# A change to a kernel

A Trainium2 kernel in raw Bass. Each change is traced through the code before it is run; then its result is given, and at the end why.

## The inputs

From the reference program:

~~~python
kernel_name = 'mk_flamingo_gated_d1_seqx_r8_a9c8e6'
~~~

The reference program's inputs, by name, type and shape:

~~~text
x: float32 [16, 128, 256]
ctx_2048: float32 [16, 128, 256]
g_xattn: float32 [1]
g_ffn: float32 [1]
L0_xattn_Wq: float32 [256, 256]
L0_xattn_Wk: float32 [256, 256]
L0_xattn_Wv: float32 [256, 256]
L0_ffn_wq_gate: int32 [704, 256]
L0_ffn_s_gate: float32 [704]
L0_ffn_wq_up: int32 [704, 256]
L0_ffn_s_up: float32 [704]
L0_ffn_wq_down: int32 [256, 704]
L0_ffn_s_down: float32 [256]
~~~

## The kernel

This version passes the check below. Parts that the changes do not touch are left out, as marked.

~~~python
from contextlib import ExitStack
import concourse.bass as bass
from concourse import mybir
ALU = mybir.AluOpType
ACT = mybir.ActivationFunctionType
AX = mybir.AxisListType
F32 = mybir.dt.float32
F32R = mybir.dt.float32r
F16 = mybir.dt.float16
I32 = mybir.dt.int32
P = 128
HD = 8
LN_EPS = 1e-5
RMS_EPS = 1e-6
ZERO_POINT = 128.0
MID_SCALE = 0.375 ** 0.2
START_SCALE = (0.375 * MID_SCALE) ** 0.2
START_BITS = 1594644007.0
RSQRT_STEPS = 9
F32R_INTEGERS = 4096.0
BLOCK = 32
SLOTW = HD + 1
HEADS_PER_OCTET = 8
LOOP = False
def build_program(nc, x, ctx, g_xattn, g_ffn, Wq, Wk, Wv, wq_gate, s_gate, wq_up, s_up, wq_down, s_down, out):
    B, S, D = x.shape
    HID = wq_gate.shape[0]
    H = D // HD
    KC = D // P
    NJ = -(-HID // P)
    LAST = HID - (NJ - 1) * P
    PAIRS = B // 2
    OCTETS = H // HEADS_PER_OCTET
    GROUPS = H // 4
    TOK = 2 * S
    assert S == P and D == 2 * P and H == 32 and B % 2 == 0 and NJ == 6
    def rows(j):
        return P if j < NJ - 1 else LAST
    def place(n):
        region, i, quadrant = (n // 12, n % 12 // 4, n % 4) if n < 24 else (2, (n - 24) // 4, n % 4)
        head = 12 * region + 3 * quadrant + i if region < 2 else 24 + 2 * quadrant + i
        return head, region, quadrant, i
    TASKS = ["turn0", "ffn3", "ffn4", "out0", "stackq0", "stackk0", "qk0", "v0", "ffn5", "y0",
             "turn1", "turn2", "y1", "out1", "stackq1", "stackk1", "qk1", "v1", "ffn0", "ffn1", "ffn2"]
    PREP = {"ffn3": 0, "ffn4": 1, "ffn5": 2, "y0": 3, "turn2": 4, "y1": 5, "ffn0": 6, "ffn1": 7, "ffn2": 8}
    NBANK = 3
    def exists(p, task):
        if task in PREP and p == 0:
            return True
        if task in ("ffn3", "ffn4", "ffn5", "y0", "y1"):
            return 0 <= p - 2 < PAIRS
        if task in ("turn2", "ffn0", "ffn1", "ffn2"):
            return 0 <= p - 1 < PAIRS
        b = 2 * p + int(task[-1])
        ahead = {"out": -1, "sta": 1, "v": 1, "v0": 1, "v1": 1, "tur": 2, "qk0": 2, "qk1": 2}[task[:3]]
        return 0 <= b + ahead < B
    FIRST, FIRST_STEADY, LAST_STEADY = -2, 2, PAIRS - 2
    def use(p, task):
        pos = TASKS.index(task)
        q = p if isinstance(p, int) else FIRST_STEADY
        n = sum(exists(i, t) for i in range(FIRST, q + 1) for k, t in enumerate(TASKS)
                if k % NBANK == pos % NBANK and (i < q or k <= pos))
        return pos % NBANK, n if isinstance(p, int) else n + len(TASKS) // NBANK * (p - FIRST_STEADY)
    def since(v, least):
        return v >= least if isinstance(v, int) else True
    with ExitStack() as stack:
        def sb(name, shape, dt=F32):
            return stack.enter_context(nc.sbuf_tensor(name, shape, dt))
        def sem(name):
            return stack.enter_context(nc.semaphore(name))
        x_all = sb("x_all", [P, B, D])
        ctx_sb = sb("ctx_sb", [P, 2, D])
# ... lines 73 to 92 left out
        ident16 = sb("ident16", [P, P], F16)
        stats = sb("stats", [P, 2, 6])
        mean_var = sb("mean_var", [P, 2, 2])
        xn = sb("xn", [P, 2, D])
        x1n = sb("x1n", [P, 2, D])
# ... lines 98 to 126 left out
        y_sb = sb("y_sb", [P, 2, D])
        score_ps = [stack.enter_context(nc.psum_tensor(f"score_ps{i}", [P, HEADS_PER_OCTET, P], F32)) for i in range(2)]
        pv_ps = stack.enter_context(nc.psum_tensor("pv_ps", [P, 512], F32))
        bank = [stack.enter_context(nc.psum_tensor(f"bank{i}", [P, 512], F32)) for i in range(NBANK)]
# ... lines 131 to 147 left out
        w_max_steps = sem("w_max_steps")
        w_max_turned = sem("w_max_turned")
# ... lines 150 to 157 left out
        stats_ready = sem("stats_ready")
        mean_ready = sem("mean_ready")
        xn_ready = sem("xn_ready")
        stats2_ready = sem("stats2_ready")
        mean2_ready = sem("mean2_ready")
# ... lines 163 to 189 left out
        result_ready = sem("result_ready")
        def tile_of(b):
            if isinstance(b, int):
                return x_all[:, b, :]
            return x_all[:, bass.ds(b, 1), :].rearrange("p a d -> p (a d)")
        def dram_tile(t, b):
            if isinstance(b, int):
                return t[b]
            return t[bass.ds(b, 1)].rearrange("a s d -> (a s) d")
        def head_view(n, part):
            per, first, count = ((3, 0, 8), (2, 24, 4))[part]
            return bass.AP(v_blocks, (n * H + first) * BLOCK,
                           [[2 * H * BLOCK, P], [per * BLOCK, count], [BLOCK + SLOTW, per], [1, HD]])
        def run(eng, iteration, first=FIRST):
            for p in range(first, FIRST_STEADY):
                iteration(p)
            if LOOP:
                with eng.Fori(FIRST_STEADY, LAST_STEADY + 1) as p:
                    iteration(p)
            else:
                for p in range(FIRST_STEADY, LAST_STEADY + 1):
                    iteration(p)
            for p in range(LAST_STEADY + 1, PAIRS + 2):
                iteration(p)
        def here(p, task):
            return exists(p, task) if isinstance(p, int) else True
        def has_tile(p, b):
            return 0 <= b < B if isinstance(p, int) else True
        block = stack.enter_context(nc.Block())
        @block.sync
        def _(sp):
            sp.dma_start(w_raw[:, 0, :, :], Wq.rearrange("(c p) d -> p c d", p=P)).then_inc(w_loaded, 16)
            for c, w in enumerate((Wk, Wv)):
                both = w.rearrange("(p two) d -> p two d", two=2)
                sp.dma_start(w_raw[:, 1:3, c, :], both).then_inc(w_loaded, 16)
            sp.dma_start(x_all[:, 0, :], x[0]).then_inc(x_loaded[0], 16)
            sp.dma_start(ctx_sb[:, 0, :], ctx[0]).then_inc(ctx_loaded[0], 16)
            sp.dma_start(x_all[:, 1, :], x[1]).then_inc(x_loaded[1], 16)
            sp.dma_start(ctx_sb[:, 1, :], ctx[1]).then_inc(ctx_loaded[1], 16)
            sp.dma_start(gates[:, 0:1], g_xattn.rearrange("(a d) -> a d", a=1).to_broadcast([P, 1])).then_inc(small_loaded, 16)
            sp.dma_start(gates[:, 1:2], g_ffn.rearrange("(a d) -> a d", a=1).to_broadcast([P, 1])).then_inc(small_loaded, 16)
            sp.dma_start(down_scale[:], s_down.rearrange("(a d) -> a d", a=1).to_broadcast([P, D])).then_inc(small_loaded, 16)
            full = (NJ - 1) * P
            for k, s in enumerate((s_gate, s_up)):
                with nc.allow_non_contiguous_dma(reason="704 scales, one to a partition"):
                    sp.dma_start(scales[:, k, 0:NJ - 1], s[0:full].rearrange("(j p) -> p j", p=P)).then_inc(small_loaded, 16)
                sp.dma_start(scales[0:LAST, k, NJ - 1:NJ], s[full:HID].rearrange("(p j) -> p j", j=1)).then_inc(small_loaded, 16)
            for k, w in enumerate((wq_gate, wq_up)):
                sp.dma_start(gu_int[:, k, 0:NJ - 1, :], w[0:full, :].rearrange("(j p) d -> p j d", p=P)).then_inc(ffn_w_loaded, 16)
                sp.dma_start(gu_int[0:LAST, k, NJ - 1, :], w[full:HID, :]).then_inc(ffn_w_loaded, 16)
            sp.dma_start(dn_int[:], wq_down.rearrange("(c p) h -> p c h", p=P)).then_inc(ffn_w_loaded, 16)
            sp.dma_start(x_all[:, 2:B, :], x[2:B].rearrange("b p d -> p b d")).then_inc(x_loaded[2], 16)
            def iteration(p):
                for e in range(2):
                    b = 2 * p + e
                    if has_tile(p, b + 1):
                        n = 1 - e
                        k, m = use(p, f"stackk{e}")
                        sp.wait_ge(drained[k], m)
                        if not since(b, 1):
                            sp.wait_ge(km_zeroed, 1)
                        for j in range(4):
                            sp.dma_start(k_masked[BLOCK * j:BLOCK * (j + 1), n, j, :, :],
                                         k_stack[BLOCK * j:BLOCK * (j + 1), n, :, :]).then_inc(km_loaded[n], 16)
                    if has_tile(p, b + 2) and has_tile(p, b + 4):
                        sp.wait_ge(ctx_turned, b + 3)
                        sp.dma_start(ctx_sb[:, e, :], dram_tile(ctx, b + 4)).then_inc(ctx_loaded[e], 16)
                    if e == 0 and (not isinstance(p, int) or p >= 2):
                        for k in range(2):
                            done = 2 * (p - 2) + k
                            sp.wait_ge(result_ready, done + 1)
                            sp.dma_start(dram_tile(out, done), tile_of(done)).then_inc(stored, 16)
            for p in range(FIRST, FIRST_STEADY):
                iteration(p)
            if LOOP:
                with sp.Fori(FIRST_STEADY, PAIRS - 2) as p:
                    iteration(p)
            else:
                for p in range(FIRST_STEADY, PAIRS - 2):
                    iteration(p)
            for p in range(PAIRS - 2, PAIRS + 2):
                iteration(p)
            sp.wait_ge(stored, 16 * B)
        @block.gpsimd
        def _(pool):
            nc.gpsimd.memset(ident[:], 0.0).then_inc(ident_zeroed, 1)
            pool.wait_ge(ident_zeroed, 1)
            nc.gpsimd.affine_select(out=ident[:], in_=ident[:], compare_op=ALU.not_equal, fill=1.0, base=0,
                                    pattern=[[-1, P]], channel_multiplier=1).then_inc(ident_ready, 1)
            pool.wait_ge(ident_ready, 1)
            nc.gpsimd.tensor_copy(ident16[:], ident[:]).then_inc(ident16_ready, 1)
            nc.gpsimd.memset(k_masked[:].bitcast(F32), 0.0).then_inc(km_zeroed, 1)
            nc.gpsimd.memset(v_blocks[:], 0.0).then_inc(v_zeroed, 1)
            pool.wait_ge(v_zeroed, 1)
            for e in range(2):
                v = v_blocks[:, e, 0:24 * BLOCK].rearrange("p (t c) -> p t c", c=3 * BLOCK)
                for i in range(3):
                    nc.gpsimd.memset(v[:, :, i * (BLOCK + SLOTW) + HD:i * (BLOCK + SLOTW) + HD + 1], 1.0)
                w = v_blocks[:, e, 24 * BLOCK:].rearrange("p (t c) -> p t c", c=2 * BLOCK)
                for i in range(2):
                    nc.gpsimd.memset(w[:, :, i * (BLOCK + SLOTW) + HD:i * (BLOCK + SLOTW) + HD + 1], 1.0)
                last = nc.gpsimd.memset(w[:, :, 3 * SLOTW - 1:3 * SLOTW], 1.0)
            last.then_inc(v_ready_ones, 1)
            def split_qk(p, e):
                b = 2 * p + e
                if not has_tile(p, b + 2):
                    return
                pool.wait_ge(qk_hi_ready, b + 3)
                nc.gpsimd.tensor_tensor(qk_parts[:, :, 1, :], qk_unit[:], qk_parts[:, :, 0, :],
                                        ALU.subtract).then_inc(qk_lo_ready, 1)
            def split_hidden(p, q, j):
                n = NJ * (p - q) + j
                pool.wait_ge(h_hi_ready, n + 1)
                r = rows(j)
                nc.gpsimd.tensor_tensor(h_lo[0:r, j, :], hidden[0:r, j % 2, :], h_hi[0:r, j, :].bitcast(F32),
                                        ALU.subtract).then_inc(h_lo_ready, 1)
            def add_attention(p, e):
                b = 2 * p + e - 1
                if has_tile(p, b):
                    k, n = use(p, f"out{e}")
                    pool.wait_ge(drained[k], n)
                    nc.gpsimd.tensor_tensor(tile_of(b), tile_of(b), attn[:], ALU.add).then_inc(x1_ready, 1)
            def add_y(p, e):
                done = 2 * (p - 2) + e
                k, n = use(p, f"y{e}")
                pool.wait_ge(drained[k], n)
                nc.gpsimd.tensor_tensor(y_sb[:, e, :], y_sb[:, e, :], down_scale[:], ALU.mult).then_inc(y_scaled, 1)
                pool.wait_ge(y_scaled, done + 1)
                nc.gpsimd.tensor_tensor(tile_of(done), tile_of(done), y_sb[:, e, :], ALU.add).then_inc(result_ready, 1)
            def real(p, task):
                return here(p, task) and not (isinstance(p, int) and p == 0)
            def iteration(p):
                if real(p, "ffn3"):
                    split_hidden(p, 2, 3)
                    split_hidden(p, 2, 4)
                add_attention(p, 0)
                if real(p, "ffn5"):
                    split_hidden(p, 2, 5)
                split_qk(p, 0)
                if real(p, "y0"):
                    add_y(p, 0)
                    add_y(p, 1)
                add_attention(p, 1)
                if real(p, "ffn0"):
                    split_hidden(p, 1, 0)
                split_qk(p, 1)
                if real(p, "ffn0"):
                    split_hidden(p, 1, 1)
                    split_hidden(p, 1, 2)
            run(pool, iteration)
        @block.scalar
        def _(act):
            for m in range(3):
                act.wait_ge(w_turned, m + 1)
                nc.scalar.copy(w_hi[:, :, m * D:(m + 1) * D],
                               score_ps[m % 2][:, 0:4, :].rearrange("p (k a) n -> p k (a n)", k=KC)
                               ).then_inc(w_hi_ready, 1)
            act.wait_ge(small_loaded, 16 * 7)
            nc.scalar.activation(tanh_gates[:], gates[:], ACT.Tanh).then_inc(tanh_ready, 1)
            def exp_octet(p, e, t):
                b = 2 * p + e
                o = OCTETS * b + t
                if not has_tile(p, b):
                    return
                act.wait_ge(scores_ready, o + 1)
                if since(o, 2):
                    act.wait_ge(pv_done, o - 1)
                nc.scalar.activation(probs[:, t % 2, :], score_ps[t % 2][:].rearrange("p h n -> p (h n)"),
                                     ACT.Exp, scale=float(HD) ** 0.5).then_inc(probs_ready, 1)
            def drain_pv(p, e):
                b = 2 * p + e
                if has_tile(p, b - 1):
                    act.wait_ge(pv_done, OCTETS * b)
                    nc.scalar.copy(o_turned[:, 1 - e, :], pv_ps[:, 0:3 * P]).then_inc(o_turned_ready, 1)
            def drain_v(p, e):
# ... lines 365 to 368 left out
                k, m = use(p, f"v{e}")
                act.wait_ge(filled[k], m)
                if not since(b, 0):
                    act.wait_ge(v_ready_ones, 1)
                src = bank[k][:, 0:24 * HD].rearrange("p (t i d) -> p t i d", i=3, d=HD)
                nc.scalar.copy(head_view(n, 0), src)
                src = bank[k][:, 24 * HD:D].rearrange("p (t i d) -> p t i d", i=2, d=HD)
                nc.scalar.copy(head_view(n, 1), src).then_inc(drained[k], 1)
            def turn_hi(p, e):
                b = 2 * p + e
                if has_tile(p, b + 2):
                    k, m = use(p, f"turn{e}")
                    act.wait_ge(filled[k], m)
                    nc.scalar.copy(xc_hi[:, e, :, :].rearrange("p a n -> p (a n)"), bank[k][:]).then_inc(xc_hi_ready, 1)
            def stack_keys(p, e):
                b = 2 * p + e
                if has_tile(p, b + 1):
                    k, m = use(p, f"stackk{e}")
                    act.wait_ge(filled[k], m)
                    nc.scalar.copy(k_stack[:, 1 - e, :, :].rearrange("p g n -> p (g n)"),
                                   bank[k][:].bitcast(F16)).then_inc(drained[k], 1)
            def square(p, e):
                b = 2 * p + e
                if has_tile(p, b + 2):
                    k, m = use(p, f"qk{e}")
                    act.wait_ge(filled[k], m)
                    if since(b, -1):
                        act.wait_ge(sums_ready, b + 2)
                    nc.scalar.activation(squares[:], bank[k][:], ACT.Square).then_inc(squares_ready, 1)
                    if since(b, -1):
                        act.wait_ge(unit_ready, b + 2)
                    nc.scalar.copy(qk_raw[:].rearrange("p h d -> p (h d)"), bank[k][:]).then_inc(drained[k], 1)
            def normalize(p, e):
                b = 2 * p + e + 3
                if has_tile(p, b):
                    act.wait_ge(norm_bias_ready, b + 1)
                    nc.scalar.activation(xn[:, 1 - e, :], tile_of(b), ACT.Identity, bias=norm_bias[:, 0:1],
                                         scale=root_y[:, 2 * H:2 * H + 1]).then_inc(xn_ready, 1)
            def normalize2(p, e):
                b = 2 * p + e - 1
                if has_tile(p, b):
                    act.wait_ge(norm_bias_ready, b + 5)
                    nc.scalar.activation(x1n[:, 1 - e, :], tile_of(b), ACT.Identity, bias=norm_bias[:, 1:2],
                                         scale=root_y[:, 2 * H + 1:2 * H + 2]).then_inc(x1n_ready, 1)
            def drain_y(p, e):
                task = f"y{e}"
                if not here(p, task):
                    return
                k, m = use(p, task)
                if isinstance(p, int) and p == 0:
                    prep(task, k, m)
                    return
                done = 2 * (p - 2) + e
                act.wait_ge(filled[k], m)
                if since(done, 2):
                    act.wait_ge(result_ready, done - 1)
                nc.scalar.copy(y_sb[:, e, :], bank[k][:, 0:D]).then_inc(drained[k], 1)
            def tanh_chunk(p, q, j):
                task = f"ffn{j}"
                if not here(p, task):
                    return
                k, m = use(p, task)
                if isinstance(p, int) and p == 0:
                    prep(task, k, m)
                    return
                n = NJ * (p - q) + j
                act.wait_ge(filled[k], m)
                if since(n, 2):
                    act.wait_ge(silu2_ready, n - 1)
                r = rows(j)
                nc.scalar.activation(tanh_g[0:r, j % 2, :], bank[k][0:r, 0:TOK], ACT.Tanh,
                                     scale=half_gate[0:r, j:j + 1]).then_inc(tanh_g_ready, 1)
            def prep(task, k, m):
                part = PREP[task]
                act.wait_ge(filled[k], m)
                if part < NJ:
                    nc.scalar.copy(gu_hi[:, part, :, :, 0:rows(part)],
# ... lines 446 to 452 left out
            def turn2_hi(p):
                if not here(p, "turn2"):
                    return
                k, m = use(p, "turn2")
                if isinstance(p, int) and p == 0:
                    prep("turn2", k, m)
                    return
                act.wait_ge(filled[k], m)
                nc.scalar.copy(x2_hi[:].rearrange("p c n -> p (c n)"), bank[k][:]).then_inc(x2_hi_ready, 1)
            def iteration(p):
                first = isinstance(p, int) and p == 0
                if first:
                    act.wait_ge(scale_steps, 2)
                exp_octet(p, 0, 0)
                drain_pv(p, 0)
                turn_hi(p, 0)
                tanh_chunk(p, 2, 3)
                tanh_chunk(p, 2, 4)
                exp_octet(p, 0, 1)
                stack_keys(p, 0)
                square(p, 0)
                exp_octet(p, 0, 2)
                drain_v(p, 0)
                tanh_chunk(p, 2, 5)
                exp_octet(p, 0, 3)
                normalize2(p, 0)
                normalize(p, 0)
                drain_y(p, 0)
                exp_octet(p, 1, 0)
                drain_pv(p, 1)
                turn_hi(p, 1)
                turn2_hi(p)
                drain_y(p, 1)
                exp_octet(p, 1, 1)
                stack_keys(p, 1)
                square(p, 1)
                exp_octet(p, 1, 2)
                drain_v(p, 1)
                tanh_chunk(p, 1, 0)
                exp_octet(p, 1, 3)
                normalize2(p, 1)
                normalize(p, 1)
                tanh_chunk(p, 1, 1)
                tanh_chunk(p, 1, 2)
            run(act, iteration)
        @block.vector
        def _(dve):
            nc.vector.memset(mean_var[:], 1.0)
            nc.vector.memset(root_in[:], 1.0)
            nc.vector.memset(weight_max[:], 0.0)
            for m in range(3):
                dve.wait_ge(w_hi_ready, m + 1)
                nc.vector.tensor_tensor(w_lo[:, :, m * D:(m + 1) * D],
                                        score_ps[m % 2][:, 0:4, :].rearrange("p (k a) n -> p k (a n)", k=KC),
                                        w_hi[:, :, m * D:(m + 1) * D].bitcast(F32), ALU.subtract).then_inc(w_lo_ready, 1)
            def statistics(p, e):
                b = 2 * p + e + 3
                if not has_tile(p, b):
                    return
                if isinstance(b, int) and b <= 2:
                    dve.wait_ge(x_loaded[b], 16)
                nc.vector.bn_stats(stats[:, 0, :], tile_of(b)).then_inc(stats_ready, 1)
            def mean(p, e):
                b = 2 * p + e + 3
                if has_tile(p, b):
                    dve.wait_ge(stats_ready, b + 1)
                    nc.vector.bn_aggr(mean_var[:, 0, :], stats[:, 0, :]).then_inc(mean_ready, 1)
            def mean2(p, e):
                b = 2 * p + e - 1
                if has_tile(p, b):
                    dve.wait_ge(stats2_ready, b + 1)
                    nc.vector.bn_aggr(mean_var[:, 1, :], stats[:, 1, :]).then_inc(mean2_ready, 1)
            def has_roots(p, b):
                return -3 <= b <= B if isinstance(p, int) else True
            def root_inputs(p, e):
                b = 2 * p + e
                if not has_roots(p, b):
                    return
                if has_tile(p, b + 2):
                    dve.wait_ge(sums_ready, b + 3)
                    nc.vector.tensor_scalar(root_in[:, 0:2 * H], sums[:], HD * RMS_EPS, None, ALU.add)
                if has_tile(p, b + 3):
                    dve.wait_ge(mean_ready, b + 4)
                if has_tile(p, b - 1):
                    dve.wait_ge(mean2_ready, b)
                nc.vector.tensor_scalar(root_in[:, 2 * H:], mean_var[:, :, 1], LN_EPS, None,
                                        ALU.add).then_inc(root_in_ready, 1)
            def root(p, e, first, last):
                b = 2 * p + e
                if not has_roots(p, b):
                    return
                for step in range(first, last):
                    if step == 0:
                        dve.wait_ge(root_in_ready, b + 4)
                        if since(b, -2):
                            dve.wait_ge(xn_ready, min(b + 3, B) if isinstance(b, int) else b + 3)
                        if since(b, 2):
                            dve.wait_ge(x1n_ready, b - 1)
                        bits = nc.vector.tensor_scalar(root_y[:].bitcast(I32), root_in[:].bitcast(I32), -0.5, START_BITS, ALU.mult, ALU.add)
                        bits.then_inc(root_steps, 1)
                        continue
                    dve.wait_ge(root_steps, RSQRT_STEPS * (b + 3) + step)
                    scale = START_SCALE if step <= 4 else MID_SCALE
                    k = (step - 1) % 4
                    if k == 0:
                        ins = nc.vector.tensor_tensor(root_xy[:], root_in[:], root_y[:], ALU.mult)
                    elif k == 1:
                        ins = nc.vector.tensor_tensor(root_v[:], root_xy[:], root_y[:], ALU.mult)
                    elif k == 2:
                        ins = nc.vector.scalar_tensor_tensor(out=root_p[:], in0=root_v[:], scalar=-10 / 3 * scale ** 2,
                                                             in1=root_v[:], op0=ALU.add, op1=ALU.mult)
                    else:
                        ins = nc.vector.scalar_tensor_tensor(out=root_y[:], in0=root_p[:], scalar=5 * scale ** 4,
                                                             in1=root_y[:], op0=ALU.add, op1=ALU.mult)
                    ins.then_inc(root_steps, 1)
            def bias(p, e):
                b = 2 * p + e
                if has_roots(p, b):
                    dve.wait_ge(root_steps, RSQRT_STEPS * (b + 4))
                    nc.vector.scalar_tensor_tensor(out=norm_bias[:], in0=mean_var[:, :, 0], scalar=-1.0, in1=root_y[:, 2 * H:],
                                                   op0=ALU.mult, op1=ALU.mult).then_inc(norm_bias_ready, 1)
            def turn_lo(p, e):
                b = 2 * p + e
                if has_tile(p, b + 2):
                    k, m = use(p, f"turn{e}")
                    dve.wait_ge(filled[k], m)
                    dve.wait_ge(xc_hi_ready, b + 3)
                    nc.vector.tensor_tensor(xc_lo[:, e, :, :].rearrange("p a n -> p (a n)"), bank[k][:],
                                            xc_hi[:, e, :, :].rearrange("p a n -> p (a n)").bitcast(F32),
                                            ALU.subtract).then_inc(drained[k], 1)
            def sum_squares(p, e):
                b = 2 * p + e
                if has_tile(p, b + 2):
                    dve.wait_ge(squares_ready, b + 3)
                    nc.vector.tensor_reduce(sums[:], squares[:].rearrange("p (h d) -> p h d", d=HD), AX.X,
                                            ALU.add).then_inc(sums_ready, 1)
            def qk_norm(p, e):
# ... lines 590 to 594 left out
                dve.wait_ge(drained[k], m)
                if since(b, -1):
                    dve.wait_ge(qk_lo_ready, b + 2)
                nc.vector.tensor_tensor(qk_unit[:], qk_raw[:],
                                        root_y[:, 0:2 * H].unsqueeze(2).to_broadcast([P, 2 * H, HD]),
                                        ALU.mult).then_inc(unit_ready, 1)
            def qk_upper(p, e):
                b = 2 * p + e
                if not has_tile(p, b + 2):
                    return
                dve.wait_ge(unit_ready, b + 3)
                if since(b, -1):
                    k, m = use(p, f"stackk{e}")
                    dve.wait_ge(filled[k], m)
                nc.vector.tensor_copy(qk_parts[:, :, 0, :], qk_unit[:]).then_inc(qk_hi_ready, 1)
            def qk_double(p, e):
                b = 2 * p + e
                if not has_tile(p, b + 1):
                    return
                dve.wait_ge(qk_lo_ready, b + 2)
                words = qk_parts[:].rearrange("p h a d -> p h (a d)").bitcast(F32)
                W = HD // 2
                nc.vector.tensor_copy(words[:, 0:H, 2 * W:4 * W], words[:, 0:H, 0:2 * W])
                nc.vector.tensor_copy(words[:, H:2 * H, 2 * W:3 * W], words[:, H:2 * H, W:2 * W])
                nc.vector.tensor_copy(words[:, H:2 * H, 3 * W:4 * W], words[:, H:2 * H, 0:W]).then_inc(qk_parts_ready, 1)
            def stack_queries(p, e):
                b = 2 * p + e
                if has_tile(p, b + 1):
                    k, m = use(p, f"stackq{e}")
                    dve.wait_ge(filled[k], m)
                    nc.vector.tensor_copy(q_stack[:, 1 - e, :, :].rearrange("p g n -> p (g n)"),
                                          bank[k][:].bitcast(F16)).then_inc(drained[k], 1)
            def out_reciprocal(p, e):
                b = 2 * p + e - 1
                if has_tile(p, b):
                    k, m = use(p, f"out{e}")
                    dve.wait_ge(filled[k], m)
                    nc.vector.reciprocal(inv_den[:], out_slots(k)[:, :, :, HD]).then_inc(inv_den_ready, 1)
            def out_slots(k):
                blocks = bank[k][:, 0:3 * P].rearrange("p (t c) -> p t c", c=BLOCK)
                return blocks[:, :, 0:3 * SLOTW].rearrange("p t (i c) -> p t i c", c=SLOTW)
            def gate_reciprocal(p, e):
                b = 2 * p + e - 1
                if has_tile(p, b):
                    dve.wait_ge(inv_den_ready, b + 1)
                    nc.vector.tensor_scalar(gated_inv[:], inv_den[:], tanh_gates[:, 0:1], None,
                                            ALU.mult).then_inc(gated_inv_ready, 1)
            def out_divide(p, e):
                b = 2 * p + e - 1
                if not has_tile(p, b):
                    return
                k, m = use(p, f"out{e}")
                dve.wait_ge(gated_inv_ready, b + 1)
                if since(b, 1):
                    dve.wait_ge(x1_ready, b)
                for t0, t1, per, h0 in ((0, 8, 3, 0), (8, 12, 2, 24)):
                    dst = attn[:, h0 * HD:(h0 + (t1 - t0) * per) * HD].rearrange("p (t i d) -> p t i d", i=per, d=HD)
                    last = nc.vector.tensor_tensor(dst, out_slots(k)[:, t0:t1, 0:per, 0:HD],
                                                   gated_inv[:, t0:t1, 0:per].unsqueeze(3).to_broadcast([P, t1 - t0, per, HD]),
                                                   ALU.mult)
                last.then_inc(drained[k], 1)
            def statistics2(p, e):
                b = 2 * p + e - 1
                if has_tile(p, b):
                    dve.wait_ge(x1_ready, b + 1)
                    nc.vector.bn_stats(stats[:, 1, :], tile_of(b)).then_inc(stats2_ready, 1)
            def gate(p, q, j):
                task = f"ffn{j}"
                if not here(p, task):
                    return
                k, m = use(p, task)
                if isinstance(p, int) and p == 0:
                    prep(task, k, m)
                    return
                n = NJ * (p - q) + j
                r = rows(j)
                if isinstance(n, int) and n == 0:
                    dve.wait_ge(scale_steps, 5)
                dve.wait_ge(tanh_g_ready, n + 1)
                nc.vector.scalar_tensor_tensor(out=silu2[0:r, j % 2, :], in0=tanh_g[0:r, j % 2, :], scalar=1.0,
                                               in1=bank[k][0:r, 0:TOK], op0=ALU.add, op1=ALU.mult).then_inc(silu2_ready, 1)
            def up(p, q, j):
                task = f"ffn{j}"
                if not here(p, task) or isinstance(p, int) and p == 0:
                    return
                k, m = use(p, task)
                n = NJ * (p - q) + j
                r = rows(j)
                dve.wait_ge(silu2_ready, n + 1)
                if since(n, 2):
                    dve.wait_ge(h_lo_ready, n - 1)
                nc.vector.scalar_tensor_tensor(out=hidden[0:r, j % 2, :], in0=silu2[0:r, j % 2, :], scalar=scales[0:r, 2, j:j + 1],
                                               in1=bank[k][0:r, TOK:2 * TOK], op0=ALU.mult, op1=ALU.mult).then_inc(drained[k], 1)
            def upper(p, q, j):
                task = f"ffn{j}"
                if not here(p, task) or isinstance(p, int) and p == 0:
                    return
                k, m = use(p, task)
                r = rows(j)
                dve.wait_ge(drained[k], m)
                nc.vector.tensor_copy(h_hi[0:r, j, :], hidden[0:r, j % 2, :]).then_inc(h_hi_ready, 1)
# ... lines 696 to 710 left out
            def turn2_lo(p):
                if not here(p, "turn2"):
                    return
                k, m = use(p, "turn2")
                if isinstance(p, int) and p == 0:
                    prep("turn2", k, m)
                    return
                dve.wait_ge(filled[k], m)
                dve.wait_ge(x2_hi_ready, p)
                nc.vector.tensor_tensor(x2_lo[:].rearrange("p c n -> p (c n)"), bank[k][:],
                                        x2_hi[:].rearrange("p c n -> p (c n)").bitcast(F32),
                                        ALU.subtract).then_inc(drained[k], 1)
            def prep_y(p, e):
                if isinstance(p, int) and p == 0:
                    prep(f"y{e}", *use(p, f"y{e}"))
# ... lines 726 to 741 left out
            def widest_weight():
                dve.wait_ge(w_converted, 1)
                nc.vector.tensor_reduce(weight_max[:, 0:1], gu_raw[:, :, 0:NJ - 1, :], AX.XYZ, ALU.max, apply_absolute_value=True)
                nc.vector.tensor_reduce(weight_max[0:LAST, 1:2], gu_raw[0:LAST, :, NJ - 1, :], AX.XY, ALU.max, apply_absolute_value=True)
                nc.vector.tensor_reduce(weight_max[:, 2:3], dn_raw[:], AX.XY, ALU.max, apply_absolute_value=True).then_inc(w_max_steps, 1)
                dve.wait_ge(w_max_steps, 1)
                nc.vector.tensor_reduce(weight_max[:, 3:4], weight_max[:, 0:3], AX.X, ALU.max).then_inc(w_max_steps, 1)
                dve.wait_ge(w_max_turned, 1)
                nc.vector.tensor_reduce(wide_max[:], pv_ps[0:1, 0:P], AX.X, ALU.max).then_inc(w_max_steps, 1)
                dve.wait_ge(w_max_steps, 3)
                nc.vector.tensor_scalar(wide[:], wide_max[:], F32R_INTEGERS, None, ALU.is_gt).then_inc(w_max_steps, 1)
            def roots(p, e, q, j):
                root_inputs(p, e)
                root(p, e, 0, 1)
                gate(p, q, j)
                root(p, e, 1, 2)
                up(p, q, j)
                root(p, e, 2, 3)
                upper(p, q, j)
                root(p, e, 3, 9)
                bias(p, e)
                qk_norm(p, e)
                qk_upper(p, e)
            def iteration(p):
                turn_lo(p, 0)
                qk_double(p, 0)
                gate(p, 2, 3)
                statistics(p, 0)
                up(p, 2, 3)
                mean(p, 0)
                gate(p, 2, 4)
                upper(p, 2, 3)
                up(p, 2, 4)
                out_reciprocal(p, 0)
                upper(p, 2, 4)
                gate_reciprocal(p, 0)
                stack_queries(p, 0)
                out_divide(p, 0)
                sum_squares(p, 0)
                statistics2(p, 0)
                mean2(p, 0)
                roots(p, 0, 2, 5)
                prep_y(p, 0)
                turn_lo(p, 1)
                qk_double(p, 1)
                turn2_lo(p)
                statistics(p, 1)
                prep_y(p, 1)
                mean(p, 1)
                out_reciprocal(p, 1)
                gate_reciprocal(p, 1)
                stack_queries(p, 1)
                out_divide(p, 1)
                sum_squares(p, 1)
                statistics2(p, 1)
                mean2(p, 1)
                roots(p, 1, 1, 0)
                gate(p, 1, 1)
                up(p, 1, 1)
                gate(p, 1, 2)
                upper(p, 1, 1)
                up(p, 1, 2)
                upper(p, 1, 2)
                if isinstance(p, int) and p == -1:
                    scale_setup()
                    convert_weights()
                    widest_weight()
            run(dve, iteration)
        @block.tensor
        def _(pe):
            pe.wait_ge(ident_ready, 1)
# ... lines 813 to 820 left out
            def claim(p, task):
                k, m = use(p, task)
                if since(m, 2):
                    pe.wait_ge(drained[k], m - 1)
                return k
            def scores(p, e, t):
                b = 2 * p + e
                if not has_tile(p, b):
                    return
                o = OCTETS * b + t
                if t == 0:
                    k, m = use(p, "stackq0") if e else use(p - 1, "stackq1")
                    pe.wait_ge(drained[k], m)
                    pe.wait_ge(km_loaded[e], 64 * (p + 1))
                if isinstance(o, int) and o == 0:
                    pe.wait_ge(w_lo_ready, 3)
                if since(o, 2):
                    pe.wait_ge(probs_ready, o - 1)
                for s in range(HEADS_PER_OCTET):
                    h = place(HEADS_PER_OCTET * t + s)[0]
                    last = nc.tensor.matmul(score_ps[t % 2][:, s, :], k_masked[:, e, h % 4, h // 4, :],
                                            q_stack[:, e, h // 4, :], start=True, stop=True)
                last.then_inc(scores_ready, 1)
            def weigh(p, e, t):
                b = 2 * p + e
                o = OCTETS * b + t - 1
                e, t = (e, t - 1) if t else (1 - e, OCTETS - 1)
                b = b if t < OCTETS - 1 else b - 1
                if not has_tile(p, b):
                    return
                pe.wait_ge(probs_ready, o + 1)
                if t == 0:
                    pe.wait_ge(v_ready_of(p, b, e)[0], v_ready_of(p, b, e)[1])
                    if since(b, 1):
                        pe.wait_ge(o_turned_ready, b)
                for s in range(HEADS_PER_OCTET):
                    h, region, quadrant, i = place(HEADS_PER_OCTET * t + s)
                    last = nc.tensor.matmul(pv_ps[BLOCK * quadrant:BLOCK * (quadrant + 1), region * P:(region + 1) * P],
                                            v_blocks[:, e, h * BLOCK:(h + 1) * BLOCK],
                                            probs[:, t % 2, s * P:(s + 1) * P],
                                            start=(i == 0), stop=(i == (2 if region < 2 else 1)),
                                            tile_position=(0, BLOCK * quadrant))
                last.then_inc(pv_done, 1)
            def v_ready_of(p, b, e):
                if e == 0:
                    k, m = use(p - 1, "v1")
                    return drained[k], m
                k, m = use(p, "v0")
                return drained[k], m
            def turn(p, e):
                b = 2 * p + e
                if not has_tile(p, b + 2):
                    return
                k = claim(p, f"turn{e}")
                pe.wait_ge(ctx_loaded[e], 16 * (p + 2))
                for c in range(KC):
                    last = nc.tensor.transpose(bank[k][:, (KC + c) * P:(KC + c + 1) * P], ctx_sb[:, e, c * P:(c + 1) * P], ident[:])
                last.then_inc(ctx_turned, 1)
                pe.wait_ge(xn_ready, b + 3)
                for c in range(KC):
                    last = nc.tensor.transpose(bank[k][:, c * P:(c + 1) * P], xn[:, e, c * P:(c + 1) * P], ident[:])
                last.then_inc(filled[k], 1)
# ... lines 883 to 890 left out
            def queries_keys(p, e):
                b = 2 * p + e
                if not has_tile(p, b + 2):
                    return
                k = claim(p, f"qk{e}")
                j, m = use(p, f"turn{e}")
                pe.wait_ge(drained[j], m)
                if isinstance(b, int) and b == -2:
                    pe.wait_ge(w_lo_ready, 3)
                project(bank[k][:, 0:D], e, 0, 0)
                project(bank[k][:, D:2 * D], e, 1, 1).then_inc(filled[k], 1)
            def values(p, e):
                b = 2 * p + e
                if not has_tile(p, b + 1):
                    return
                k = claim(p, f"v{e}")
                project(bank[k][:, 0:D], 1 - e, 1, 2).then_inc(filled[k], 1)
            def stacks(p, e):
                b = 2 * p + e
                if not has_tile(p, b + 1):
                    return
                if isinstance(b, int) and b == -1:
                    pe.wait_ge(ident16_ready, 1)
                for name in ("stackq", "stackk"):
                    k = claim(p, f"{name}{e}")
                    if name == "stackq":
                        pe.wait_ge(qk_parts_ready, b + 2)
                    dst = bank[k][:].bitcast(F16)
                    for g in range(GROUPS):
                        h = 4 * g + (0 if name == "stackq" else H)
                        src = qk_parts[:, h:h + 4, :, :].rearrange("p h a d -> p (h a d)")
                        last = nc.tensor.transpose(dst[:, g * P:(g + 1) * P], src, ident16[:])
                    last.then_inc(filled[k], 1)
            def out_rows(p, e):
                b = 2 * p + e
                if not has_tile(p, b - 1):
                    return
                k = claim(p, f"out{e}")
                pe.wait_ge(o_turned_ready, b)
                for r in range(3):
                    last = nc.tensor.transpose(bank[k][:, r * P:(r + 1) * P], o_turned[:, 1 - e, r * P:(r + 1) * P], ident[:])
                last.then_inc(filled[k], 1)
# ... lines 933 to 960 left out
            def chunk(p, j, wide_weights):
                task = f"ffn{j}"
                if not here(p, task):
                    return
                if isinstance(p, int) and p == 0:
                    return prep(task)
                k = claim(p, task)
                if j == 0:
                    i, m = use(p, "turn2")
                    pe.wait_ge(drained[i], m)
                r = rows(j)
                for a in range(2):
                    n = 0
                    for c in range(KC):
                        for w, xx in products(wide_weights, gu_hi, gu_lo, x2_hi, x2_lo):
                            n += 1
                            last = nc.tensor.matmul(bank[k][0:r, a * TOK:(a + 1) * TOK], w[:, j, a, c, 0:r], xx[:, c, :],
                                                    start=(n == 1), stop=(n == (4 if wide_weights else 2) * KC))
                last.then_inc(filled[k], 1)
            def products(wide_weights, w_upper, w_lower, upper, lower):
                pairs = [(w_upper, upper), (w_upper, lower)]
                return pairs + [(w_lower, upper), (w_lower, lower)] if wide_weights else pairs
            def down(p, e, wide_weights):
                task = f"y{e}"
                if not here(p, task):
                    return
                if isinstance(p, int) and p == 0:
                    return prep(task)
                k = claim(p, task)
                n = 0
                for j in range(NJ):
                    if e == 0 and j >= 3:
                        pe.wait_ge(h_lo_ready, NJ * (p - 2) + j + 1)
                    r = rows(j)
                    for w, hh in products(wide_weights, dn_hi, dn_lo, h_hi, h_lo):
                        n += 1
                        last = nc.tensor.matmul(bank[k][:, 0:D], hh[0:r, j, e * P:(e + 1) * P], w[0:r, j, :],
                                                start=(n == 1), stop=(n == (4 if wide_weights else 2) * NJ))
                last.then_inc(filled[k], 1)
            def iteration(p, wide_weights=False):
                scores(p, 0, 0)
                weigh(p, 0, 0)
                turn(p, 0)
                chunk(p, 3, wide_weights)
                chunk(p, 4, wide_weights)
                scores(p, 0, 1)
                out_rows(p, 0)
                stacks(p, 0)
                queries_keys(p, 0)
                weigh(p, 0, 1)
                scores(p, 0, 2)
                values(p, 0)
                chunk(p, 5, wide_weights)
                weigh(p, 0, 2)
                scores(p, 0, 3)
                down(p, 0, wide_weights)
                weigh(p, 0, 3)
                scores(p, 1, 0)
                weigh(p, 1, 0)
                turn(p, 1)
                turn2(p)
                down(p, 1, wide_weights)
                scores(p, 1, 1)
                out_rows(p, 1)
                stacks(p, 1)
                queries_keys(p, 1)
                weigh(p, 1, 1)
                scores(p, 1, 2)
                values(p, 1)
                chunk(p, 0, wide_weights)
                weigh(p, 1, 2)
                scores(p, 1, 3)
                chunk(p, 1, wide_weights)
                chunk(p, 2, wide_weights)
                weigh(p, 1, 3)
            for p in range(FIRST, 1):
                iteration(p)
                if p == -1:
                    pe.wait_ge(w_max_steps, 2)
                    nc.tensor.transpose(pv_ps[0:1, 0:P], weight_max[:, 3:4], ident[:]).then_inc(w_max_turned, 1)
            pe.wait_ge(w_max_steps, 4)
            any_wide = pe.alloc_register("any_wide")
            pe.reg_load(any_wide, wide[:])
            with pe.If_ne(any_wide, 0):
                run(pe, lambda p: iteration(p, True), 1)
            with pe.Else():
                run(pe, lambda p: iteration(p, False), 1)
INPUTS = ["x", "ctx_2048", "g_xattn", "g_ffn", "L0_xattn_Wq", "L0_xattn_Wk", "L0_xattn_Wv", "L0_ffn_wq_gate",
          "L0_ffn_s_gate", "L0_ffn_wq_up", "L0_ffn_s_up", "L0_ffn_wq_down", "L0_ffn_s_down"]
def kernel(**inputs):
    import numpy as np
    import concourse.bacc as bacc
    from concourse.bass_utils import run_bass_kernel_spmd
    nc = bacc.Bacc("TRN2", target_bir_lowering=False, num_devices=1)
    arrays, args = {}, []
    for name in INPUTS:
        a = np.ascontiguousarray(inputs[name])
        arrays[f"{name}_dram"] = a
        args.append(nc.dram_tensor(f"{name}_dram", a.shape, mybir.dt.from_np(a.dtype), kind="ExternalInput").ap())
    x = arrays["x_dram"]
    args.append(nc.dram_tensor("out_dram", x.shape, mybir.dt.from_np(x.dtype), kind="ExternalOutput").ap())
# ... lines 1062 to 1065 left out
~~~

## The check

Each version is built for the chip and then run in the instruction-level simulator with its race detector on. The run must end, and the outputs must be finite and agree with the reference within bounds. A version can fail by a data race, a semaphore race, a deadlock, NaN or inf, wrong values, a read of memory that it has not written, or a refusal by the build. The simulator fills memory that was never written with NaN and refuses most reads of bytes that still belong to an earlier tile.

## Change 1, to the kernel above

~~~diff
--- before.py
+++ after.py
@@ -21,7 +21,7 @@
 BLOCK = 32
 SLOTW = HD + 1
 HEADS_PER_OCTET = 8
-LOOP = False
+LOOP = True
 def build_program(nc, x, ctx, g_xattn, g_ffn, Wq, Wk, Wv, wq_gate, s_gate, wq_up, s_up, wq_down, s_down, out):
     B, S, D = x.shape
     HID = wq_gate.shape[0]
@@ -54,7 +54,7 @@
         b = 2 * p + int(task[-1])
         ahead = {"out": -1, "sta": 1, "v": 1, "v0": 1, "v1": 1, "tur": 2, "qk0": 2, "qk1": 2}[task[:3]]
         return 0 <= b + ahead < B
-    FIRST, FIRST_STEADY, LAST_STEADY = -2, 2, PAIRS - 2
+    FIRST, FIRST_STEADY, LAST_STEADY = -2, 2, PAIRS - 3
     def use(p, task):
         pos = TASKS.index(task)
         q = p if isinstance(p, int) else FIRST_STEADY
@@ -257,7 +257,7 @@
                     if e == 0 and (not isinstance(p, int) or p >= 2):
                         for k in range(2):
                             done = 2 * (p - 2) + k
-                            sp.wait_ge(result_ready, done + 1)
+                            sp.wait_ge(result_ready, done + 3)
                             sp.dma_start(dram_tile(out, done), tile_of(done)).then_inc(stored, 16)
             for p in range(FIRST, FIRST_STEADY):
                 iteration(p)
@@ -290,6 +290,8 @@
                     nc.gpsimd.memset(w[:, :, i * (BLOCK + SLOTW) + HD:i * (BLOCK + SLOTW) + HD + 1], 1.0)
                 last = nc.gpsimd.memset(w[:, :, 3 * SLOTW - 1:3 * SLOTW], 1.0)
             last.then_inc(v_ready_ones, 1)
+            nc.gpsimd.memset(y_sb[:, 0, :], 0.0).then_inc(result_ready, 1)
+            nc.gpsimd.memset(y_sb[:, 1, :], 0.0).then_inc(result_ready, 1)
             def split_qk(p, e):
                 b = 2 * p + e
                 if not has_tile(p, b + 2):
@@ -420,8 +422,7 @@
                     return
                 done = 2 * (p - 2) + e
                 act.wait_ge(filled[k], m)
-                if since(done, 2):
-                    act.wait_ge(result_ready, done - 1)
+                act.wait_ge(result_ready, done + 1)
                 nc.scalar.copy(y_sb[:, e, :], bank[k][:, 0:D]).then_inc(drained[k], 1)
             def tanh_chunk(p, q, j):
                 task = f"ffn{j}"
@@ -515,26 +516,25 @@
             def mean(p, e):
                 b = 2 * p + e + 3
                 if has_tile(p, b):
-                    dve.wait_ge(stats_ready, b + 1)
+                    if not has_tile(p, b - 2):
+                        dve.wait_ge(stats_ready, b + 1)
                     nc.vector.bn_aggr(mean_var[:, 0, :], stats[:, 0, :]).then_inc(mean_ready, 1)
-            def mean2(p, e):
-                b = 2 * p + e - 1
-                if has_tile(p, b):
-                    dve.wait_ge(stats2_ready, b + 1)
-                    nc.vector.bn_aggr(mean_var[:, 1, :], stats[:, 1, :]).then_inc(mean2_ready, 1)
             def has_roots(p, b):
                 return -3 <= b <= B if isinstance(p, int) else True
             def root_inputs(p, e):
                 b = 2 * p + e
                 if not has_roots(p, b):
                     return
+                if has_tile(p, b - 1):
+                    dve.wait_ge(stats2_ready, b)
                 if has_tile(p, b + 2):
                     dve.wait_ge(sums_ready, b + 3)
                     nc.vector.tensor_scalar(root_in[:, 0:2 * H], sums[:], HD * RMS_EPS, None, ALU.add)
+                if has_tile(p, b - 1):
+                    nc.vector.bn_aggr(mean_var[:, 1, :], stats[:, 1, :]).then_inc(mean2_ready, 1)
+                    dve.wait_ge(mean2_ready, b)
                 if has_tile(p, b + 3):
                     dve.wait_ge(mean_ready, b + 4)
-                if has_tile(p, b - 1):
-                    dve.wait_ge(mean2_ready, b)
                 nc.vector.tensor_scalar(root_in[:, 2 * H:], mean_var[:, :, 1], LN_EPS, None,
                                         ALU.add).then_inc(root_in_ready, 1)
             def root(p, e, first, last):
@@ -612,6 +612,8 @@
                 if not has_tile(p, b + 1):
                     return
                 dve.wait_ge(qk_lo_ready, b + 2)
+                if has_tile(p, b + 3):
+                    dve.wait_ge(stats_ready, b + 4)
                 words = qk_parts[:].rearrange("p h a d -> p h (a d)").bitcast(F32)
                 W = HD // 2
                 nc.vector.tensor_copy(words[:, 0:H, 2 * W:4 * W], words[:, 0:H, 0:2 * W])
@@ -764,37 +766,35 @@
                 qk_upper(p, e)
             def iteration(p):
                 turn_lo(p, 0)
+                statistics(p, 0)
                 qk_double(p, 0)
+                mean(p, 0)
                 gate(p, 2, 3)
-                statistics(p, 0)
                 up(p, 2, 3)
-                mean(p, 0)
                 gate(p, 2, 4)
                 upper(p, 2, 3)
                 up(p, 2, 4)
                 out_reciprocal(p, 0)
                 upper(p, 2, 4)
                 gate_reciprocal(p, 0)
+                out_divide(p, 0)
                 stack_queries(p, 0)
-                out_divide(p, 0)
                 sum_squares(p, 0)
                 statistics2(p, 0)
-                mean2(p, 0)
                 roots(p, 0, 2, 5)
                 prep_y(p, 0)
                 turn_lo(p, 1)
+                statistics(p, 1)
                 qk_double(p, 1)
+                mean(p, 1)
                 turn2_lo(p)
-                statistics(p, 1)
                 prep_y(p, 1)
-                mean(p, 1)
                 out_reciprocal(p, 1)
                 gate_reciprocal(p, 1)
+                out_divide(p, 1)
                 stack_queries(p, 1)
-                out_divide(p, 1)
                 sum_squares(p, 1)
                 statistics2(p, 1)
-                mean2(p, 1)
                 roots(p, 1, 1, 0)
                 gate(p, 1, 1)
                 up(p, 1, 1)
@@ -853,6 +853,8 @@
                     pe.wait_ge(v_ready_of(p, b, e)[0], v_ready_of(p, b, e)[1])
                     if since(b, 1):
                         pe.wait_ge(o_turned_ready, b)
+                    else:
+                        pe.wait_ge(w_max_steps, 3)
                 for s in range(HEADS_PER_OCTET):
                     h, region, quadrant, i = place(HEADS_PER_OCTET * t + s)
                     last = nc.tensor.matmul(pv_ps[BLOCK * quadrant:BLOCK * (quadrant + 1), region * P:(region + 1) * P],
@@ -1005,16 +1007,16 @@
                 chunk(p, 4, wide_weights)
                 scores(p, 0, 1)
                 out_rows(p, 0)
+                weigh(p, 0, 1)
                 stacks(p, 0)
                 queries_keys(p, 0)
-                weigh(p, 0, 1)
                 scores(p, 0, 2)
+                weigh(p, 0, 2)
                 values(p, 0)
                 chunk(p, 5, wide_weights)
-                weigh(p, 0, 2)
                 scores(p, 0, 3)
+                weigh(p, 0, 3)
                 down(p, 0, wide_weights)
-                weigh(p, 0, 3)
                 scores(p, 1, 0)
                 weigh(p, 1, 0)
                 turn(p, 1)
@@ -1022,17 +1024,17 @@
                 down(p, 1, wide_weights)
                 scores(p, 1, 1)
                 out_rows(p, 1)
+                weigh(p, 1, 1)
                 stacks(p, 1)
                 queries_keys(p, 1)
-                weigh(p, 1, 1)
                 scores(p, 1, 2)
+                weigh(p, 1, 2)
                 values(p, 1)
                 chunk(p, 0, wide_weights)
-                weigh(p, 1, 2)
                 scores(p, 1, 3)
+                weigh(p, 1, 3)
                 chunk(p, 1, wide_weights)
                 chunk(p, 2, wide_weights)
-                weigh(p, 1, 3)
             for p in range(FIRST, 1):
                 iteration(p)
                 if p == -1:
~~~

### Trace

1. Hunks in diff order.
 - `LOOP = True`: the `run` and SP steady trips become `Fori` with a symbolic p.
 - `LAST_STEADY` becomes PAIRS-3.
 - SP's output wait becomes `result_ready >= done + 3`.
 - Pool adds two memsets of `y_sb`, each incrementing `result_ready`.
 - `drain_y` waits `result_ready >= done + 1` without a condition.
 - `mean` waits on `stats_ready` only where tile b-2 is absent; `mean2` goes.
 - `root_inputs` takes the `stats2_ready` wait and the second `bn_aggr`.
 - `qk_double` gains a `stats_ready` wait.
 - DVE order: `statistics` and `mean` surround `qk_double`; `out_divide` precedes `stack_queries`.
 - `weigh` gains `w_max_steps >= 3` for the first tile.
 - PE order: `weigh` calls move earlier.

2. Loop bounds. `run` gives `Fori(2, PAIRS-2)`, so p = 2..PAIRS-3, and the tail starts at PAIRS-2. SP has the same bounds. A symbolic p makes `has_tile` and `here` true, so every trip must be full. At p = PAIRS-3, e = 1: the largest tile index is b+4 = 2·PAIRS-1 = B-1, in SP's context load. `statistics` reaches b+3 = B-2. At p = 2 the lowest are `done` = 0 and tile b-1 = 3. All exist. With the old bound, p = PAIRS-2 would have reached tile B in `statistics(p, 1)`; the hunk removes that trip. For PAIRS above 4 the loop has at least one trip.

3. Do symbolic `use` counts agree with the unrolled ones? There are 21 tasks over 3 banks, 7 per bank per trip. `use(p, task)` is the count at p = 2 plus 7(p-2). From p = 2 on all tasks exist until the tail: `ffn3` needs p-2 < PAIRS, `turn` needs b+2 < B. `use(p - 1, "stackq1")` at p = 2 yields the p = 2 count minus 7. The tasks after `stackq1` in trip 1 (`stackk1`, `qk1`, `v1`, `ffn0` to `ffn2`) all exist, since p-1 = 0 is in range, and those up to it in trip 2 exist, so minus 7 is exact. `use(p - 1, "v1")` follows likewise. The integer tail recounts from FIRST and meets the same numbers.

4. Conditions that a symbolic p changes. `since` is true; at p = 2, b = 4 and o = 16, so each guarded wait was due anyway. `x_loaded` is skipped for symbolic b, but tile 2's statistics in an integer trip waited on `x_loaded[2]`, the one DMA that brings `x[2:B]`. `min(b + 3, B)` becomes b+3, at most B-2. `km_zeroed` and `v_ready_ones` were waited for in early trips. Slices by a runtime tile go through `bass.ds(b, 1)` in `tile_of` and `dram_tile`, which cover both load and store. PE's loop stands inside `If_ne` or `Else`; exactly one branch runs and both issue the same semaphore increments.

5. `result_ready`. The memsets bring it to 2, and the result of tile `done` brings it to done+3, which is SP's new wait. `drain_y` for done = 0 waits 1 (memset of slot 0), done = 1 waits 2, done = 2 waits 3 (tile 0's result, which read slot 0). Could a wait be met by another increment? All increments come from Pool in program order. `add_y` for done = 0 itself follows `drained` of `y0`, so it cannot arrive before `drain_y(2, 0)` has passed. Does the memset race with the ACT copy? `act.wait_ge(result_ready, done + 1)` orders it per slot. The memset targets SBUF fp32 on Pool, which is legal, and `y_sb` has 2 slots.

6. `stats[:, 0]`. `mean` for tile bm = 2p+e+3 now relies on `qk_double`, placed before it. At p = -2, e = 1, bm = 0: tile -2 is absent, so it waits itself, 1. At p = -1, e = 1, bm = 2: tile 0 exists, and `qk_double` (b = -1) runs because tile 0 exists, waiting `stats_ready >= 3`. In the loop both tiles exist and the wait is b+4 = bm+1. The two conditions are complementary, so the read-after-write that the Trainium skill (VectorE) says the DRAIN does not protect has its semaphore.
 Writing `stats[:, 0]` earlier is safe from the previous read because `root_inputs` waited `mean_ready`. `mean_var[:, 0]` was last read by `bias`; `normalize` uses `norm_bias` instead. In steady trips `qk_upper` later waits on `unit_ready` from the instruction behind `bias` on the same in-order engine, before `mean`.

7. `mean2` folded in. `statistics2` for tile b-1 makes `stats2_ready` b, and the moved wait is `b`, where tile b-1 exists. `bn_aggr` then raises `mean2_ready` to b, followed by `dve.wait_ge(mean2_ready, b)` before the `tensor_scalar` that reads `mean_var[:, :, 1]`. Does `has_roots` drop a trip? Tile b-1 exists for 1 <= b <= B, inside -3..B. No aggregate is lost. The `sums` read keeps `sums_ready`, and the `root_in[:, 0:2 * H]` write precedes the incrementing instruction as well as a full wait on a later DVE result. Reuse of `stats[:, 1]` is behind `mean2_ready`.

8. `out_divide` before `stack_queries`. `out0` is in bank 0 and `stackq0` in bank 1; `out1` is bank 1 and `stackq1` bank 2, so no bank's `drained` order changes. Can it block the queries? It waits `x1_ready >= 2p+e-1`. `statistics2` of the preceding tile already waited for that value on DVE, so nothing new is held. PE fills `out` before `stackq`, and PE's `out_rows` needs `o_turned_ready`, from ACT's earlier `drain_pv`. Closed.

9. PE reorder, p in the middle, b = 2p. `weigh(p, 0, 1)` needs probs 4b+1, `v1` of p-1 drained, and `o_turned_ready >= b`, which `out_rows` has just needed: ACT's `exp_octet(p,0,0)` and `drain_pv` come first in its trip. `weigh(p, 0, 2)` needs probs 4b+2 from `exp_octet(p,0,1)`, behind `tanh_chunk` 3 and 4, whose chunks PE issued earlier.
 `weigh(p, 0, 3)` needs 4b+3 from octet 2, behind `stack_keys` and `square`, whose fills precede it on PE. `square` needs only the previous tile's sums and unit. Octet 2 needs `pv_done >= 4b+1`, issued; octet 3 needs 4b+2, issued by `weigh(p,0,2)`.
 For e = 1 the same holds: `drain_y(p, 1)` and `turn2_hi` before octet 1 have their PE work issued, and `v0` drained precedes. No cycle. The order of `weigh` calls among themselves is unchanged, so flags in `pv_ps` are unchanged too; the other matmuls use other banks.

10. `w_max_steps >= 3`, reached only for t = 0 and b = 0, in `weigh(0, 0, 1)`. DVE reaches 2 in trip -1, PE then issues the transpose into `pv_ps`, DVE reduces `pv_ps[0:1, 0:P]` and reaches 3. That needs nothing from PE's trip 0, so there is no deadlock, and the wait orders PE's first `pv_ps` write after DVE's read.

11. The left-out lines (`convert_weights`, `drain_v`, `kernel`, `prep`, `project`, `qk_norm`, `scale_setup`, `turn2`) are not in the diff and are not judged. The riskiest new access is `mean` reading `stats[:, 0]` without its own wait; `dve.wait_ge(stats_ready, b + 4)` closes it. The remaining doubt is the runtime-indexed loop. The forecast is a pass.

Verdict before the run: it passes the check (chance of passing: 82 in 100).

### Result

The version passed the check.

## Why change 1 passed

A near version failed with a data race:

~~~text
PsumBankConflict: PSUM bank conflict (core 0): PE WRITE(pv_ps) and the earlier DVE READ(pv_ps) both use PSUM bank 4, partitions 0-31, and nothing orders them: the earlier instruction is DVE instruction #74 and engine PE is only synchronized with DVE instructions through #73.
Prior Instruction I-1173 : DVE TensorReduce wait:S[w_max_turned]>=1 out=[dt.float32@wide_max_set:[[1, 1], [1, 1]]] in=[dt.float32@pv_ps_set:[[512, 1], [1, 128]]] op=AluOpType.max axis=AxisListType.X  update:S[w_max_steps]++1
[cut]
~~~

From that version to this one:

~~~diff
--- before.py
+++ after.py
@@ -854,4 +854,6 @@
                     if since(b, 1):
                         pe.wait_ge(o_turned_ready, b)
+                    else:
+                        pe.wait_ge(w_max_steps, 3)
                 for s in range(HEADS_PER_OCTET):
                     h, region, quadrant, i = place(HEADS_PER_OCTET * t + s)
~~~

The place that broke in the near version is `pv_ps`, which serves twice around trip 0. At the end of trip -1 PE transposes `weight_max` into it and DVE's `widest_weight` reduces `pv_ps[0:1, 0:P]`, raising `w_max_steps` to 3. The first attention write is `weigh(0, 0, 1)`, tile 0.

In the kernel before the change, `stacks(0, 0)` preceded that write. Its `pe.wait_ge(qk_parts_ready, b + 2)` asks for 2, raised by trip 0's `qk_double`, which stands behind the reduce in DVE's order. Moving `weigh(p, 0, 1)` ahead of `stacks` takes that cover away. `scores_ready`, `probs_ready` and `v1` do not lead back to the reduce, and `since(b, 1)` is false for b = 0.

The near version lacks only the `else` branch. Its message names the pair: PE's write against DVE's TensorReduce #74, bank 4, partitions 0-31, with PE synchronized only through #73 (likely the reduce that raises `w_max_steps` to 2). `pe.wait_ge(w_max_steps, 3)` waits on #74's own increment. It cannot deadlock, since that reduce needs only the transpose issued before trip 0.

The deciding rule, in the message and the Trainium skill's PSUM page, is that two engines on one bank and quadrant must be ordered. That page says a chip raises `PSUM_COLLISION`; the near version was not run there.

The trace in hindsight. The forecast was right. Step 10 decided it: "the wait orders PE's first `pv_ps` write after DVE's read", with 3 as the value the reduce raises, and no need of PE's trip 0. Step 9 examined the moved `weigh` calls for deadlock and flags, but did not name the cover lost with the move, `qk_parts_ready >= 2`. Step 11 ranked `mean` as the riskiest access; the near run shows that the `pv_ps` reuse breaks without the added `else` wait, and it does not test `mean`. The pass settles, for the simulator, the doubt about the runtime-indexed loop. No verdict rested on left-out lines."}

To carry over. When PE work is moved ahead of a block that waits on another engine, check the first trip for PSUM a setup phase shared: the waits left behind may have been all that ordered its last read before the first new write.
